# A change to a kernel

A Trainium2 kernel in raw Bass. Each change is traced through the code before it is run; then its result is given, and at the end why.

## The inputs

From the reference program:

~~~python
kernel_name = 'mk_xattn_ffn_d2_seqx_r8_52d185'
~~~

The reference program's inputs, by name, type and shape:

~~~text
x: float32 [4, 256, 256]
ctx_512: float32 [4, 256, 64]
mask_SxS2_bk1: bool [256, 256]
mask_BxS2_bf0: bool [4, 256]
L0_xattn_Wq: float32 [2048, 256]
L0_xattn_w_kc_q: float32 [16, 128, 192]
L0_xattn_w_kc_kv: float32 [16, 128, 64]
L0_xattn_W_qr: float32 [16, 192, 64]
L0_xattn_W_kr: float32 [16, 64, 64]
L0_xattn_Wo: float32 [256, 2048]
L0_ffn_w_fc: float32 [1024, 256]
L0_ffn_w_proj: float32 [256, 1024]
L1_xattn_Wq: float32 [64, 64]
L1_xattn_bq: float32 [64]
L1_xattn_Wk: float32 [64, 64]
L1_xattn_bk: float32 [64]
L1_ffn_w_router: float32 [256]
L1_ffn_b_router: float32 []
L1_ffn_norm1_w: float32 [256]
L1_ffn_wv: float32 [256, 256]
L1_ffn_bv: float32 [256]
L1_ffn_wo: float32 [256, 256]
L1_ffn_norm2_w: float32 [256]
L1_ffn_w_gate: float32 [256, 704]
L1_ffn_w_up: float32 [256, 704]
L1_ffn_w_down: float32 [704, 256]
~~~

## The kernel

This version passes the check below. Parts that the changes do not touch are left out, as marked.

~~~python
from contextlib import ExitStack
import concourse.bass as bass
from concourse import mybir
ALU = mybir.AluOpType
ACT = mybir.ActivationFunctionType
AX = mybir.AxisListType.X
F32 = mybir.dt.float32
F32R = mybir.dt.float32r
BF16 = mybir.dt.bfloat16
U16 = mybir.dt.uint16
U8 = mybir.dt.uint8
ABSMAX = bass.bass_isa.ReduceOp.absmax
P = 128
B, S, D = 4, 256, 256
TOK = B * S
NT = TOK // P
DK = D // P
H, K, DC, DCQ, R = 16, 128, 64, 192, 64
PAIRS = H // 2
RT = 2 * DCQ // P
CH = 512
FF0 = 4 * D
# ... lines 23 to 27 left out
MASKED = -1.5e38
NUNIT = 2 * B
SLOTS = 12
OUT_BANK = (0, 7, 2, 1, 3, 4, 5, 6)
EARLY = 3
PREPS = 4
PROBS = 3
QK_AFTER = (4, 6, 11, 13)
QSTEPS = 2 * RT
ALLQ = PAIRS * QSTEPS
GROUPS = 2 * PAIRS
HALF = DCQ // 2
Q_BANK = (0, 1, 3, 4, 5, 6)
PIECE = 512
W8_PIECES = 2 * DK * FF0 // PIECE
C_WQ = 0
C_KCQ = C_WQ + 2 * D
C_KCKV = C_KCQ + 2 * DCQ
C_WO = C_KCKV + 2 * DC
C_QR = C_WO + 2 * D
C_KR = C_QR + 2 * DCQ
BLOB = C_KR + P
NBLOB = 2
A_ID = 0
A_CT = A_ID + P
A_ST = A_CT + S
A_CN = A_ST + S
A_SN = A_CN + 2 * DC
CA = A_SN + 2 * DC
B_CQ = 0
B_SQ = B_CQ + RT * S
CB = B_SQ + RT * S
M_N1, M_N2, M_BV, M_BQ, M_BK, M_BR = 0, 2, 4, 6, 7, 8
CM = 9
def build(nc, x, ctx_t, ctx_n, blob, const_a, const_b, wq1_t, wk1_t, attn_mask, key_mask,
          w_fc_t, w_proj_t, small, w_router, wv_t, wo, w_gate, w_up, w_down, out):
    with ExitStack() as ctx:
        def sb(name, shape, dt=F32):
            return ctx.enter_context(nc.sbuf_tensor(name, shape, dt))
        def sem(name):
            return ctx.enter_context(nc.semaphore(name))
# ... lines 69 to 85 left out
        sm = sb("sm", [P, CM])
        wfc8 = sb("wfc8", [P, DK, FF0], BF16)
        wpr8 = sb("wpr8", [P, FT0, D], BF16)
        bf_m = sb("bf_m", [P, 2, TOK], BF16)
        ident16 = sb("ident16", [P, P], BF16)
# ... lines 91 to 117 left out
        with ExitStack() as loop_only:
            def part(name, shape, dt=F32R):
                return loop_only.enter_context(nc.sbuf_tensor(name, shape, dt))
# ... lines 121 to 130 left out
        wvs = sb("wvs", [P, DK, D])
        wos = sb("wos", [P, DK, D])
# ... lines 133 to 157 left out
        wvo = cb[:, 0:DK * D].rearrange("p (a b) -> p a b", a=DK)
        bvo = cb[:, DK * D:(DK + 1) * D]
        bvb = cb[:, (DK + 1) * D:(DK + 1) * D + DK * P].rearrange("p (a b) -> p a b", a=DK)
        bank = [ctx.enter_context(nc.psum_tensor(f"bank{i}", [P, 512], F32)) for i in range(8)]
        pq, pu, pT, pW = bank[0], bank[2], bank[4], bank[7]
        pS, pV = [bank[1], bank[3]], [bank[5], bank[6]]
        def fold_bank(f, i):
            return bank[i] if f == 0 and i < 3 else pW
        d_x, d_ca, d_cb, d_ctx, d_small, d_mask = (sem(n) for n in
                                                    ("d_x", "d_ca", "d_cb", "d_ctx", "d_small", "d_mask"))
        d_router, d_x2 = sem("d_router"), sem("d_x2")
        d_blob = [sem(f"d_blob{i}") for i in range(NBLOB)]
        d_wqk1, d_fc, d_pr, d_ffn1, d_wvo, d_out = (sem(n) for n in
                                                    ("d_wqk1", "d_fc", "d_pr", "d_ffn1", "d_wvo", "d_out"))
# ... lines 172 to 184 left out
        rot_ready, joined, rope_high = sem("rot_ready"), sem("joined"), sem("rope_high")
# ... lines 186 to 193 left out
        wmax_here, wscale_ready, wcast_ready, w8_ready = (sem(n) for n in
                                                         ("wmax_here", "wscale_ready", "wcast_ready", "w8_ready"))
# ... lines 196 to 207 left out
        vo_ready, vo_copied = sem("vo_ready"), sem("vo_copied")
        bvb_ready, wgu_ready = sem("bvb_ready"), sem("wgu_ready")
        res_ready, h_ready, ssq_ready = sem("res_ready"), sem("h_ready"), sem("ssq_ready")
        h2_ready = sem("h2_ready")
        gate_ready, silu_ready, act_ready = sem("gate_ready"), sem("silu_ready"), sem("act_ready")
        down_ready, y_ready, base_ready = sem("down_ready"), sem("y_ready"), sem("base_ready")
# ... lines 214 to 217 left out
        def w_view(f, start, n, parts=2):
            return wb[f % NBLOB][:, start:start + parts * n].rearrange("p (h n) -> p h n", h=parts)
        def w1_parts_of(w, i, folded):
            quarters = folded[:, 0:2 * DCQ].rearrange("p (u n) -> p u n", u=2)
            return ((w[:, i, 0:2 * P].rearrange("p (u n) -> p u n", u=2), quarters[:, :, 0:P]),
                    (w[:, i, 2 * P:3 * P].rearrange("p (u n) -> p u n", u=2), quarters[:, :, P:DCQ]))
        def w8_piece(j):
            half, lo = j // (W8_PIECES // 2), j % (W8_PIECES // 2) * PIECE
            dst = (wfc8, wpr8)[half][:].rearrange("p a b -> p (a b)")
            return half, (wst, wst2)[half][:, lo:lo + PIECE], dst[:, lo:lo + PIECE], \
                bf_m[:].rearrange("p a t -> p (a t)")[:, j % 4 * PIECE:(j % 4 + 1) * PIECE]
        def q_bank(m):
            return bank[Q_BANK[m]] if m < QSTEPS else pq
        def rots(n):
            if n == 1:
                return [cT[:, PAIRS - 3 + i, :].rearrange("p (a s) -> p a s", a=2) for i in range(3)]
            return [rot_low[:], rot_up[:], rot_z[:]]
        def hbuf(t):
            return big[:, 0:2, :].rearrange("p a (t d) -> p (a t) d", d=D)[:, t, :]
        def atbuf(t):
            return big[:, 2:4, :].rearrange("p a (t d) -> p (a t) d", d=D)[:, t, :]
        def res_bank(t):
            return bank[t]
        def silu(n):
            return tails[0][:, n % 2, 0, :]
        def gatedT(ft, lo, n):
            m = min(P, FF1 - ft * P)
            return [tails[0][:, 0, 1:3, :], tails[0][:, 1, 1:3, :], tails[1][:, 0, 0:2, :], tails[1][:, 1, 0:2, :],
                    big[:, 4:5, :].rearrange("p a (b s) -> p (a b) s", b=2),
                    big[:, 5:6, :].rearrange("p a (b s) -> p (a b) s", b=2)][ft][0:m, lo // CH, lo % CH:lo % CH + n]
        block = ctx.enter_context(nc.Block())
        @block.sync
        def _(sp):
            x_v = x.rearrange("(t p) d -> p t d", p=P)
            sp.dma_start(xs[:, 0:4, :], x_v[:, 0:4, :]).then_inc(d_x, 16)
            sp.dma_start(xs[:, 4:8, :], x_v[:, 4:8, :]).then_inc(d_x2, 16)
            sp.dma_start(ca[:], const_a).then_inc(d_ca, 16)
            sp.dma_start(wb[0], blob[0]).then_inc(d_blob[0], 16)
            sp.dma_start(cb[:], const_b).then_inc(d_cb, 16)
            sp.dma_start(wb[1], blob[1]).then_inc(d_blob[1], 16)
            sp.dma_start(ctxT[:], ctx_t.rearrange("p (a t) -> p a t", a=2)).then_inc(d_ctx, 16)
            sp.dma_start(ctxn, ctx_n.rearrange("(t p) d -> p t d", p=P)).then_inc(d_ctx, 16)
            sp.dma_start(sm[:], small).then_inc(d_small, 16)
            sp.wait_ge(turned, 4)
            sp.dma_start(wst.rearrange("p (k f) -> p k f", k=DK),
                         w_fc_t.rearrange("(k p) f -> p k f", p=P)).then_inc(d_fc, 16)
            sp.wait_ge(kv_ready, 1)
            sp.dma_start(wst2.rearrange("p (k f) -> p k f", k=FT0),
                         w_proj_t.rearrange("(k p) f -> p k f", p=P)).then_inc(d_pr, 16)
            for f in range(NBLOB, PAIRS):
                sp.wait_ge(prep_ready, PREPS * (f - NBLOB + 1))
                sp.dma_start(wb[f % NBLOB], blob[f]).then_inc(d_blob[f % NBLOB], 16)
            sp.wait_ge(prep_ready, PREPS * PAIRS)
            sp.dma_start(wg, w_gate.rearrange("(k p) f -> p k f", p=P)).then_inc(d_ffn1, 16)
            sp.dma_start(wu, w_up.rearrange("(k p) f -> p k f", p=P)).then_inc(d_ffn1, 16)
            sp.wait_ge(scores_ready, NUNIT * PAIRS)
            sp.dma_start(ctx1[:], ctx_t[0:HK1, 0:TOK]).then_inc(ctx1_here, 16)
            sp.dma_start(wqk1[:, 0, :], wq1_t).then_inc(d_wqk1, 16)
            sp.dma_start(wqk1[:, 1, :], wk1_t).then_inc(d_wqk1, 16)
            sp.dma_start(mA[:], attn_mask.rearrange("(a p) s -> p a s", p=P)).then_inc(d_mask, 16)
            sp.dma_start(mK[:].rearrange("p b s -> p (b s)"),
                         key_mask.rearrange("(o b) s -> o (b s)", o=1).to_broadcast([P, TOK])).then_inc(d_mask, 16)
            sp.dma_start(wvs[:], wv_t.rearrange("(k p) f -> p k f", p=P)).then_inc(d_wvo, 16)
            sp.dma_start(wos[:], wo.rearrange("(k p) f -> p k f", p=P)).then_inc(d_wvo, 16)
            sp.dma_start(wr[:], w_router.rearrange("(o d) -> o d", o=1).to_broadcast([P, D])).then_inc(d_router, 16)
            full = FF1 // P
            sp.dma_start(wd[:, 0:full, :],
                         w_down[0:full * P, :].rearrange("(k p) f -> p k f", p=P)).then_inc(d_ffn1, 16)
            sp.dma_start(wd[0:FF1 - full * P, full, :], w_down[full * P:FF1, :]).then_inc(d_ffn1, 16)
            out_v = out.rearrange("(t p) d -> p t d", p=P)
            for t in range(NT):
                sp.wait_ge(y_ready, t + 1)
                sp.dma_start(out_v[:, t, :], qk1[:, t, :]).then_inc(d_out, 16)
            sp.wait_ge(d_out, 16 * NT)
        @block.gpsimd
        def _(pool):
            steps = [0]
            def in_order(ins):
                steps[0] += 1
                ins.then_inc(pool_step, 1)
                pool.wait_ge(pool_step, steps[0])
            def power(n, a, b, o):
                pool.wait_ge(variance_ready, n)
                pool.tensor_tensor(o, a, b, ALU.pow).then_inc(power_ready, 1)
# ... lines 302 to 307 left out
            def turn_keys(i, tab):
                t = ca[:, tab:tab + S].unsqueeze(1).to_broadcast([P, B, S])
                cv = ctxT[:, i, :].rearrange("p (b s) -> p b s", b=B)
                pool.tensor_tensor(cv, cv, t, ALU.mult).then_inc(kv_turned, 1)
            def join(n, z):
                pool.wait_ge(rot_ready, RT * n + 2 + z)
                low, up, rz = rots(n)
                if z:
                    pool.tensor_tensor(rz[:, 0, :], rz[:, 0, :], rz[:, 1, :], ALU.add).then_inc(joined, 1)
                else:
                    pool.tensor_tensor(low, low, up, ALU.add).then_inc(joined, 1)
            def norm_probs(n):
                pool.wait_ge(sum_turned, n + 1)
                p = prob[n % PROBS]
                pool.tensor_tensor(p[:], p[:], rinv[:, n % PROBS, :].unsqueeze(2).to_broadcast([P, 2, S]),
                                   ALU.mult).then_inc(normed, 1)
# ... lines 324 to 341 left out
            in_order(ins)
            in_order(pool.tensor_tensor(kv_rows, kv_rows, kt.rearrange("p b a d -> p (b a) d"), ALU.add))
            pool.memset(ones, 1.0)
            pool.memset(pad, 0.0).then_inc(kva_ready, 1)
            join(1, 1)
            for it in range(1, PAIRS + 1):
                for slot in range(SLOTS):
                    m = QSTEPS * it + slot // 2
                    if 2 <= slot <= NUNIT + 1:
                        norm_probs(NUNIT * (it - 1) + slot - 2)
                    if slot % 2 == 1 and m < ALLQ and m % RT:
                        join(m // RT, m % RT - 1)
            pool.wait_ge(d_mask, 32)
            in_order(pool.tensor_scalar(ktmp[:].rearrange("p (b s) -> p b s", b=B), mK[:], MASKED, None,
                                        ALU.mult))
            for b in range(B):
                mb = mbias[:, 2 * b:2 * b + 2, :]
                kb = ktmp[:, b * S:(b + 1) * S].unsqueeze(1).to_broadcast([P, 2, S])
                in_order(pool.tensor_scalar(mb, mA[:], MASKED, None, ALU.mult))
                ins = pool.tensor_tensor(mb, mb, kb, ALU.add)
            ins.then_inc(mbias_ready, 1)
            pool.wait_ge(d_small, 16)
            pool.wait_ge(rot_ready, ALLQ)
            for k in range(DK):
                in_order(pool.memset(bvb[:, k, :], 1.0))
                ins = pool.tensor_scalar(bvb[:, k, :], bvb[:, k, :], sm[:, M_BV + k:M_BV + k + 1], None, ALU.mult)
            ins.then_inc(bvb_ready, 1)
            def scale_rows(w):
                for k in range(DK):
                    ins = pool.tensor_scalar(w[:, k, :], w[:, k, :], sm[:, M_N2 + k:M_N2 + k + 1], None, ALU.mult)
                ins.then_inc(wgu_ready, 1)
            pool.wait_ge(d_ffn1, 64)
            scale_rows(wg)
            power(2, c_ve[:], minus_half[:], c_y[:])
            pool.wait_ge(inv_ready, 1)
            for t in range(NT):
                pool.tensor_scalar(xn[:, t, :], xs[:, t, :], negmean[:, t:t + 1], xscale[:, t:t + 1],
                                   ALU.add, ALU.mult).then_inc(v_ready, 1)
            scale_rows(wu)
            def powers(n, gr):
                lo, hi = gr * NT // 2, (gr + 1) * NT // 2
                power(n, c_ve[:, lo:hi], minus_half[:, lo:hi], c_y[:, lo:hi])
            for n, gr in ((3, 0), (4, 1), (5, 0), (6, 0), (7, 0), (8, 1), (9, 1), (10, 1)):
                powers(n, gr)
            pool.wait_ge(norm_ready, 3 * NT)
            pool.tensor_tensor(qk1[:], xs[:], xn[:], ALU.add).then_inc(base_ready, 1)
        @block.scalar
        def _(act):
            def turned_copy(first, dst, done, parts):
                for n, i in enumerate(parts):
                    act.wait_ge(turned, first + n + 1)
                    act.copy(dst[:, i % 2, (i // 2) * CH:(i // 2 + 1) * CH], bank[4 + i][:]).then_inc(done, 1)
            def fold_copy(f, i):
                pW = fold_bank(f, i)
                act.wait_ge(prep_ready, PREPS * f + i + 1)
                if i < 2:
                    for to, src in w1_parts_of(w1[f % 2][0], i, pW):
                        ins = act.copy(to, src)
                    ins.then_inc(w1_high, 1)
                elif i == 2:
                    act.copy(wqk[f % 2][0][:], pW[:, 0:RT * P]).then_inc(wqk_high, 1)
                else:
                    act.copy(wkvo[:, f, :], pW[:, 0:D]).then_inc(wkvo_ready, 1)
            fold_copy(0, 0)
            fold_copy(0, 1)
# ... lines 407 to 409 left out
            def rope_high_xy(n):
                act.wait_ge(joined, 2 * n + 1)
                if n >= 2:
                    act.wait_ge(u_ready, RT * (n - 2) + 2)
                act.copy(qr[n % 2][0][:, 0:2, :], rots(n)[0]).then_inc(rope_high, 1)
            def rope_high_z(n):
                act.wait_ge(joined, 2 * n + 2)
                if n >= 2:
                    act.wait_ge(u_ready, RT * (n - 2) + 3)
                act.copy(qr[n % 2][0][:, 2, :], rots(n)[2][:, 0, :]).then_inc(rope_high, 1)
            def u_copy(n):
                act.wait_ge(u_ready, RT * (n + 1))
                if n >= 2:
                    act.wait_ge(scores_ready, NUNIT // 2 * (n - 1))
                for h in range(2):
                    lo, hi = h * DC, (h + 1) * DC
                    ins = act.copy(uT[n % 2][lo:hi, h, :], pu[lo:hi, :])
                ins.then_inc(u_high, 1)
# ... lines 428 to 432 left out
            act.wait_ge(kv_ready, 1)
            act.copy(kvT[0][:], ktmp[:]).then_inc(kv_high, 1)
            rope_high_xy(1)
            u_copy(0)
            fold_copy(1, 2)
            fold_copy(1, 3)
            for it in range(1, PAIRS + 1):
                f, g = it, it - 1
                for slot in range(SLOTS):
                    m = QSTEPS * it + slot // 2
                    if 4 <= slot <= NUNIT + 3:
                        n = NUNIT * g + slot - 4
                        act.wait_ge(probsT_ready, n + 1)
                        if n >= 2:
                            act.wait_ge(pv_ready, n - 1)
                        act.copy(probT[n % 2][:].rearrange("p a s -> p (a s)"), pT[:]).then_inc(probsT_copied, 1)
                    if 1 <= slot <= NUNIT:
                        n = NUNIT * g + slot - 1
# ... lines 451 to 466 left out
                    if f + 1 < PAIRS and slot in (2, 4, 6, 8):
                        fold_copy(f + 1, slot // 2 - 1)
                    if 3 <= it < 3 + W8_PIECES // 2 and slot in (0, 11):
                        j = 2 * (it - 3) + slot // 11
                        half, src, _, step = w8_piece(j)
                        act.wait_ge(wscale_ready, 1)
                        if j >= 4:
                            act.wait_ge(w8_ready, j - 3)
                        act.activation(step, src, ACT.Abs, scale=wsi20[:, half:half + 1])
                        act.activation(src, src, ACT.Copy, scale=wsi[:, half:half + 1]).then_inc(wcast_ready, 1)
            def step_sizes(c):
                for t in range(4 * c, 4 * c + 4):
                    act.wait_ge(v_ready, t + 1)
                    act.activation(steps_x[:, t, :], xn[:, t, :], ACT.Abs, scale=2.0 ** 20).then_inc(m_ready, 1)
            def x8T_copies(c):
                act.wait_ge(x8T_ready, c + 1)
                for k in range(DK):
                    act.copy(x8T[:, k, c * CH:(c + 1) * CH],
                             bank[4 + 2 * c + k][:].bitcast(BF16)[:, 0:CH]).then_inc(x8T_copied, 1)
            def z_square(n):
                c, ft = n // FT0, n % FT0
                act.wait_ge(z_copied, n + 1)
                r = relu[:, ft, c * CH:(c + 1) * CH]
                act.activation(r, r, ACT.Square).then_inc(z2_ready, 1)
            act.wait_ge(d_small, 16)
            for i in range(2):
                for c in range(2):
                    n = 2 * i + c
                    act.wait_ge(qk_ready, n + 1)
                    act.activation(proj1[:, i, c * CH:(c + 1) * CH], bank[4 + n][0:HK1, :], ACT.Identity,
                                   bias=sm[0:HK1, M_BQ + i:M_BQ + i + 1]).then_inc(qk_copied, 1)
            step_sizes(0)
            step_sizes(1)
            x8T_copies(0)
            x8T_copies(1)
            for n in range(2 * FT0):
                z_square(n)
                if n in QK_AFTER:
                    b = QK_AFTER.index(n)
                    act.wait_ge(qk_ready, 4 + b + 1)
                    act.activation(qk1[:, 2 * b:2 * b + 2, :].rearrange("p a s -> p (a s)"), bank[4 + b][:], ACT.Copy,
                                   scale=float(HK1) ** -0.5).then_inc(qk_copied, 1)
            act.wait_ge(hscale_ready, 1)
            act.wait_ge(w8_ready, W8_PIECES)
            act.wait_ge(mbias_ready, 1)
            act.wait_ge(z2_ready, 2 * FT0)
            for t in range(NT):
                r = relu[:, :, t * P:(t + 1) * P]
                if t >= 3:
                    act.wait_ge(h8_ready, t - 2)
                m = hm[t % 3].rearrange("p (f s) -> p f s", f=FT0)
                act.activation(m, r, ACT.Copy, scale=sc[:, 1:2])
                v = hv[t % 3].rearrange("p (f s) -> p f s", f=FT0)
                act.activation(v, r, ACT.Copy, scale=sc[:, 0:1]).then_inc(square_ready, 1)
            for k in range(DK):
                act.wait_ge(vo_ready, k + 1)
                act.activation(wvo[:, k, :], bank[k][:, 0:D], ACT.Copy,
                               scale=sm[:, M_N1 + k:M_N1 + k + 1]).then_inc(vo_copied, 1)
            act.wait_ge(vo_ready, 3)
            act.copy(bvo, bank[2][:, 0:D]).then_inc(vo_copied, 1)
            def softmax(c):
                act.wait_ge(gated_ready, c + 1)
                for t in range(4 * c, 4 * c + 4):
                    act.activation(xn[:, t, :], xn[:, t, :], ACT.Exp, bias=c_m[:, t:t + 1],
                                   accum_out=ssq[:, t:t + 1]).then_inc(soft_ready, 1)
            softmax(0)
            turned_copy(4, tailT, turned_copied, (0, 1))
            def h_squares(c):
                for t in range(4 * c, 4 * c + 4):
                    act.wait_ge(h_ready, t + 1)
                    act.activation(mbias[:, t, :], hbuf(t), ACT.Square, accum_out=ssq[:, t:t + 1]).then_inc(ssq_ready, 1)
            h_squares(0)
# ... lines 539 to 553 left out
        def _(dve):
            steps = [0]
            def in_order(ins):
                steps[0] += 1
                ins.then_inc(dve_step, 1)
                dve.wait_ge(dve_step, steps[0])
            def newton(n, o, lo=0, hi=NT):
                y, w, ve = c_y[:, lo:hi], c_t[:, lo:hi], c_ve[:, lo:hi]
                dve.wait_ge(power_ready, n)
                in_order(dve.tensor_tensor(w, y, y, ALU.mult))
                in_order(dve.tensor_tensor(w, w, ve, ALU.mult))
                in_order(dve.tensor_scalar(w, w, -0.5, 1.5, ALU.mult, ALU.add))
                in_order(dve.tensor_tensor(o[:, lo:hi], y, w, ALU.mult))
            def aggregate(n, lo=0, hi=NT):
                for t in range(lo, hi):
                    ins = dve.bn_aggr(mv[:, t, :], stats[:, t, :])
                in_order(ins)
                dve.tensor_scalar(c_ve[:, lo:hi], mv[:, lo:hi, 1], 1e-5, None, ALU.add).then_inc(variance_ready, 1)
                dve.wait_ge(variance_ready, n)
            def statistics(n):
                aggregate(n)
                newton(n, rstd)
            def normalise(t):
                return dve.tensor_scalar(xn[:, t, :], xs[:, t, :], mv[:, t, 0:1], rstd[:, t:t + 1],
                                         ALU.subtract, ALU.mult)
            def w1_low(f, i):
                dve.wait_ge(w1_high, 2 * f + i + 1)
                for (to, src), (high, _) in zip(w1_parts_of(w1[f % 2][1], i, fold_bank(f, i)),
                                                w1_parts_of(w1[f % 2][0], i, fold_bank(f, i))):
                    ins = dve.tensor_tensor(to, src, high.bitcast(F32), ALU.subtract)
                ins.then_inc(w1_parts, 1)
            def wqk_low(f):
                dve.wait_ge(wqk_high, f + 1)
                dve.tensor_tensor(wqk[f % 2][1][:], fold_bank(f, 2)[:, 0:RT * P], wqk[f % 2][0][:].bitcast(F32),
                                  ALU.subtract).then_inc(wqk_parts, 1)
            def turned_low(i):
                dst = (i % 2, slice((i // 2) * CH, (i // 2 + 1) * CH))
                dve.wait_ge(turned_high, i + 1)
                dve.tensor_tensor(xnT[1][:, dst[0], dst[1]], bank[4 + i][:], xnT[0][:, dst[0], dst[1]].bitcast(F32),
                                  ALU.subtract).then_inc(turned_copied, 1)
            def tokens(ap):
                return ap.rearrange("p (b s) -> p b s", b=2)
            def angles(tab, r, lo=0, hi=P):
                return tab[lo:hi, r, :].unsqueeze(1).to_broadcast([hi - lo, 2, S])
            def rope(m):
# ... lines 599 to 610 left out
                else:
# ... lines 612 to 614 left out
                    for lo, to in ((0, DC), (DC, 0)):
                        ins = dve.tensor_tensor(tokens(rz[to:to + DC, 1, :]), tokens(src[lo:lo + DC, :]),
                                                angles(sinq, 2, lo, lo + DC), ALU.mult)
                ins.then_inc(rot_ready, 1)
            def rope_lows(n, half):
                dve.wait_ge(rope_high, 2 * n + half + 1)
                r = slice(0, 2) if half == 0 else slice(2, 3)
                src = rots(n)[0] if half == 0 else rots(n)[2][:, 0:1, :]
                dve.tensor_tensor(qr[n % 2][1][:, r, :], src, qr[n % 2][0][:, r, :].bitcast(F32),
                                  ALU.subtract).then_inc(rope_low, 1)
# ... lines 625 to 632 left out
            dve.wait_ge(d_ca, 16)
            dve.tensor_copy(ident16[:], ident).then_inc(ident16_ready, 1)
            for i in range(2):
                w1_low(0, i)
# ... lines 637 to 642 left out
            def u_low(n):
                dve.wait_ge(u_high, n + 1)
                for h in range(2):
                    lo, hi, other = h * DC, (h + 1) * DC, (1 - h) * DC
                    ins = dve.tensor_tensor(uT[n % 2][other:other + DC, h, :], pu[lo:hi, :],
                                            uT[n % 2][lo:hi, h, :].bitcast(F32), ALU.subtract)
                ins.then_inc(u_copied, 1)
# ... lines 650 to 666 left out
            for it in range(1, PAIRS + 1):
                f, g = it, it - 1
                for slot in range(SLOTS):
                    m = QSTEPS * it + slot // 2
                    if 1 <= slot <= NUNIT:
# ... lines 672 to 675 left out
                        dve.tensor_reduce(negmax[:, n % 2, :], pS[n % 2][:].rearrange("p (a s) -> p a s", a=2), AX, ALU.max,
                                          negate=True).then_inc(max_ready, 1)
                    if 2 <= slot <= NUNIT + 1:
                        n = NUNIT * g + slot - 2
# ... lines 680 to 706 left out
                    if it == 2 and slot == 10:
                        dve.wait_ge(wmax_turned, 1)
                        in_order(dve.tensor_reduce(wcol[:], pW[:, 0:P], AX, ALU.max))
                        dve.tensor_scalar(wdiag[:], ident[:, 0:2], wcol[:], None, ALU.mult).then_inc(wdiag_ready, 1)
                    if it == 3 and slot == 0:
                        dve.wait_ge(wmax_here, 1)
                        in_order(dve.tensor_scalar(ws[:], pW[:, P:P + 2], 1.0 / FP8_MAX, 1e-6, ALU.mult, ALU.max))
                        in_order(dve.reciprocal(wsi[:], ws[:]))
                        dve.tensor_scalar(wsi20[:], wsi[:], 2.0 ** 20, None, ALU.mult).then_inc(wscale_ready, 1)
                    if 3 <= it < 4 + W8_PIECES // 2 and slot in (1, 3):
                        j = 2 * (it - 3) - (slot == 1)
                        if 0 <= j < W8_PIECES:
# ... lines 719 to 722 left out
                            dve.scalar_tensor_tensor(out=dst, in0=step, scalar=1.5 * 2.0 ** 14, in1=src,
                                                     op0=ALU.max, op1=ALU.subtract).then_inc(w8_ready, 1)
            for t in range(NT):
                dve.wait_ge(attn_ready, t + 1)
# ... lines 727 to 747 left out
            in_order(dve.reciprocal(sc[:, 3:4], sc[:, 2:3]))
            dve.wait_ge(w8_ready, W8_PIECES)
            dve.tensor_scalar(xscale[:], rstd[:], sc[:, 3:4], None, ALU.mult).then_inc(inv_ready, 1)
            for t in range(NT):
                dve.wait_ge(m_ready, t + 1)
# ... lines 753 to 779 left out
            def x2_tile(t):
                dve.wait_ge(mlp_ready, t + 1)
                dve.scalar_tensor_tensor(out=xs[:, t, :], in0=bank[4 + t % 4][:, 0:D], scalar=sc[:, 2:3],
                                         in1=xs[:, t, :], op0=ALU.mult, op1=ALU.add).then_inc(x2_ready, 1)
                dve.wait_ge(x2_ready, t + 1)
                return dve.bn_stats(stats[:, t, :], xs[:, t, :])
            half = NT // 2
            groups = ((0, half), (half, NT))
            def gate_scores(gr):
                for t in range(*groups[gr]):
                    dve.scalar_tensor_tensor(out=xn[:, t, :], in0=xs[:, t, :], scalar=mv[:, t, 0:1], in1=qk1[:, t, :],
                                             op0=ALU.subtract, op1=ALU.mult).then_inc(norm_ready, 1)
            def mask_scores(gr):
                lo, hi = groups[gr]
                newton(3 + gr, rstd, lo, hi)
                dve.wait_ge(norm_ready, NT + hi)
                for t in range(lo, hi):
                    ins = dve.scalar_tensor_tensor(out=xn[:, t, :], in0=xn[:, t, :], scalar=rstd[:, t:t + 1],
                                                   in1=mbias[:, t, :], op0=ALU.mult, op1=ALU.add)
                in_order(ins)
            def largest(gr):
                lo, hi = groups[gr]
                dve.tensor_reduce(c_m[:, lo:hi], xn[:, lo:hi, :], AX, ALU.max, negate=True).then_inc(gated_ready, 1)
            def x3_tiles(gr):
                lo, hi = groups[gr]
                dve.wait_ge(soft_ready, hi)
                in_order(dve.reciprocal(c_r[:, lo:hi], ssq[:, lo:hi]))
                for t in range(lo, hi):
                    dve.scalar_tensor_tensor(out=xs[:, t, :], in0=xn[:, t, :], scalar=c_r[:, t:t + 1],
                                             in1=xs[:, t, :], op0=ALU.mult, op1=ALU.add).then_inc(x3_ready, 1)
                for t in range(lo, hi):
                    dve.wait_ge(x3_ready, t + 1)
                    ins = dve.bn_stats(stats[:, t, :], xs[:, t, :])
                in_order(ins)
                aggregate(5 + 3 * gr, lo, hi)
            def norm_tiles(gr):
                lo, hi = groups[gr]
                newton(5 + 3 * gr, rstd, lo, hi)
                for t in range(lo, hi):
                    normalise(t).then_inc(norm_ready, 1)
                in_order(dve.tensor_tensor(c_ve[:, lo:hi], rstd[:, lo:hi], rstd[:, lo:hi], ALU.mult))
                in_order(dve.tensor_tensor(c_ve[:, lo:hi], c_ve[:, lo:hi], mv[:, lo:hi, 1], ALU.mult))
                dve.tensor_scalar(c_ve[:, lo:hi], c_ve[:, lo:hi], 1e-6, None, ALU.add).then_inc(variance_ready, 1)
            def h_tiles(gr):
                newton(6 + 3 * gr, r1, *groups[gr])
                dve.wait_ge(vo_copied, 3)
                dve.wait_ge(norm_ready, 2 * NT + groups[gr][1])
                for t in range(*groups[gr]):
                    dve.wait_ge(res_ready, t + 1)
                    in_order(dve.scalar_tensor_tensor(out=atbuf(t), in0=res_bank(t)[:, 0:D], scalar=r1[:, t:t + 1],
                                                      in1=bvo, op0=ALU.mult, op1=ALU.add))
                    dve.tensor_tensor(hbuf(t), atbuf(t), xn[:, t, :], ALU.add).then_inc(h_ready, 1)
            def h_square(gr):
                lo, hi = groups[gr]
                dve.wait_ge(ssq_ready, hi)
                dve.tensor_scalar(c_ve[:, lo:hi], ssq[:, lo:hi], 1.0 / D, 1e-6, ALU.mult,
                                  ALU.add).then_inc(variance_ready, 1)
            def h2_tiles(gr):
                lo, hi = groups[gr]
                dve.wait_ge(variance_ready, 7 + 3 * gr)
                newton(7 + 3 * gr, r2, lo, hi)
                for t in range(lo, hi):
                    dve.tensor_scalar(hbuf(t), hbuf(t), r2[:, t:t + 1], None, ALU.mult).then_inc(h2_ready, 1)
            for t in range(NT + 2):
                if t < NT:
# ... lines 845 to 905 left out
        def _(pe):
            def turn(n, src, ready, per, parts):
                for i in parts:
                    c, k = i // 2, i % 2
                    for t in range(4):
                        if k == 0:
                            pe.wait_ge(ready, per + 4 * c + t + 1)
                        ins = pe.transpose(bank[4 + i][:, t * P:(t + 1) * P], src(4 * c + t)[:, k * P:(k + 1) * P], ident)
                    ins.then_inc(turned, 1)
            def product(o, a, b, start, stop):
                pe.matmul(o, a[0], b[0], start=start, stop=False)
                pe.matmul(o, a[0], b[1], start=False, stop=False)
                return pe.matmul(o, a[1], b[0], start=False, stop=stop)
# ... lines 919 to 948 left out
            def latent_q(m):
# ... lines 950 to 954 left out
                if m > QSTEPS:
                    pe.wait_ge(rot_ready, m)
                elif m == QSTEPS:
                    pe.wait_ge(rot_ready, 1)
                for k in range(DK):
                    ins = product(q_bank(m)[:], [w[:, k, r * P:(r + 1) * P] for w in w1[f % 2]],
                                  [w[:, k, c * CH:(c + 1) * CH] for w in xnT], k == 0, k == DK - 1)
                ins.then_inc(q_ready, 1)
            def latent_u(n, r):
                f = n // 2
                pe.wait_ge(rope_low, 2 * n + r // 2 + 1)
                if r == 0:
                    pe.wait_ge(wqk_parts, f + 1)
                    if n:
                        pe.wait_ge(u_copied, n)
                product(pu[:], [w[:, r * P:(r + 1) * P] for w in wqk[f % 2]],
                        [w[:, r, :] for w in qr[n % 2]], r == 0, r == RT - 1).then_inc(u_ready, 1)
            def scores(g, k):
# ... lines 973 to 977 left out
                else:
                    pe.wait_ge(rot_ready, 2 + n)
                for st in range(2):
                    at = (b % 2) * S + st * P
# ... lines 982 to 985 left out
            def turn_probs(g, k):
                n = NUNIT * g + k
                pe.wait_ge(normed, n + 1)
                if n:
                    pe.wait_ge(probsT_copied, n)
                else:
                    pe.wait_ge(rot_ready, QSTEPS)
                for lt in range(2):
                    for st in range(2):
                        ins = pe.transpose(pT[:, lt * S + st * P:lt * S + (st + 1) * P],
                                           prob[n % PROBS][:, st, lt * P:(lt + 1) * P], ident)
                ins.then_inc(probsT_ready, 1)
            def context(g, k):
                b, h = k // 2, k % 2
                n = NUNIT * g + k
                pe.wait_ge(probsT_copied, n + 1)
                if h == 0 and B * g + b >= 2:
                    pe.wait_ge(cT_copied, B * g + b - 1)
                for lt in range(2):
                    ins = pe.matmul(pV[b % 2][:, 0:S], kva[:, (2 * (2 * b + lt) + 1 - h) * DC:(2 * (2 * b + lt) + 1 - h) * DC + P],
                                    probT[n % 2][:, lt, :], start=(h == 0 and lt == 0), stop=(h == 1 and lt == 1))
                ins.then_inc(pv_ready, 1)
            def project(t, f):
                return pe.matmul(bank[OUT_BANK[t]][:, 0:D], cT[:, f, t * P:(t + 1) * P], wkvo[:, f, :],
                                 start=(f == 0), stop=(f == PAIRS - 1))
# ... lines 1011 to 1027 left out
            for it in range(1, PAIRS + 1):
                f, g = it, it - 1
                for slot in range(SLOTS):
# ... lines 1031 to 1044 left out
                    if it == PAIRS and 1 <= slot:
                        for n in range(2 * slot - 2, min(2 * slot, EARLY * (PAIRS - 1))):
                            t, pair = n // (PAIRS - 1), n % (PAIRS - 1)
                            if n == 0:
                                pe.wait_ge(cT_copied, B * (PAIRS - 1))
                                pe.wait_ge(rot_ready, ALLQ)
                                pe.wait_ge(wkvo_ready, PAIRS)
                            if t == 2:
# ... lines 1053 to 1064 left out
                    if it == 2 and slot == 11:
                        pe.wait_ge(wdiag_ready, 1)
                        pe.matmul(pW[:, P:P + 2], ones, wdiag[:], start=True, stop=True).then_inc(wmax_here, 1)
                    if 3 <= slot <= NUNIT + 2:
                        turn_probs(g, slot - 3)
            pe.wait_ge(wkvo_ready, PAIRS)
            for t in range(NT):
                pe.wait_ge(cT_copied, B * (PAIRS - 1) + t // 2 + 1)
                if t == EARLY:
                    pe.wait_ge(probs_ready, NUNIT * PAIRS)
                    pe.wait_ge(probsT_copied, NUNIT * PAIRS)
                for f in range(PAIRS):
                    if t >= EARLY or f == PAIRS - 1:
                        ins = project(t, f)
                ins.then_inc(attn_ready, 1)
            pe.wait_ge(x1_ready, NT)
            def largest_everywhere(n, w):
                pe.wait_ge(pad_ready, n)
                pe.transpose(bank[n - 1][:, 0:P], pad, ident).then_inc(turned_max, 1)
                pe.wait_ge(cast_ready, n)
                pe.matmul(bank[n + 1][:, 0:w], ones, cast[:, 0:w], start=True, stop=True).then_inc(everywhere, 1)
            def turn_x8(c):
                for t in range(4 * c, 4 * c + 4):
                    pe.wait_ge(x8_ready, t + 1)
                    for k in range(DK):
                        ins = pe.transpose(bank[4 + 2 * c + k][:].bitcast(BF16)[:, t % 4 * P:(t % 4 + 1) * P],
                                           x8[:, t, k * P:(k + 1) * P], ident16[:])
                ins.then_inc(x8T_ready, 1)
            def expand(n):
                c, ft = n // FT0, n % FT0
                if ft == 0:
                    pe.wait_ge(x8T_copied, 2 * c + 2)
                if n >= 4:
                    pe.wait_ge(z_copied, n - 3)
                for k in range(DK):
                    ins = pe.matmul(bank[n % 4][:], wfc8[:, k, ft * P:(ft + 1) * P],
                                    x8T[:, k, c * CH:(c + 1) * CH], start=(k == 0), stop=(k == DK - 1))
                ins.then_inc(z_ready, 1)
            pe.wait_ge(d_wqk1, 32)
            pe.wait_ge(ctx1_here, 16)
            for i in range(2):
                for c in range(2):
                    pe.matmul(bank[4 + 2 * i + c][0:HK1, :], wqk1[:, i, :], ctx1[:, c * CH:(c + 1) * CH],
                              start=True, stop=True).then_inc(qk_ready, 1)
            largest_everywhere(1, 2)
            pe.wait_ge(qk_copied, 4)
            pe.wait_ge(ident16_ready, 1)
            turn_x8(0)
            turn_x8(1)
            pe.wait_ge(w8_ready, W8_PIECES)
            pe.wait_ge(inv_ready, 1)
            for n in range(2 * FT0):
                expand(n)
                if n + 2 in QK_AFTER:
                    b = QK_AFTER.index(n + 2)
                    if b == 2:
                        pe.wait_ge(x8T_copied, 4)
                    for a in range(2):
                        t = 2 * b + a
                        ins = pe.matmul(bank[4 + b][:, a * S:(a + 1) * S], proj1[:, 0, t * P:(t + 1) * P],
                                        proj1[:, 1, b * S:(b + 1) * S], start=True, stop=True)
                    ins.then_inc(qk_ready, 1)
            largest_everywhere(2, 4)
            pe.wait_ge(qk_copied, 8)
            pe.wait_ge(d_wvo, 32)
            pe.wait_ge(hscale_ready, 1)
            for m in range(DK):
                for k in range(DK):
                    ins = pe.matmul(bank[m][:, 0:D], wvs[:, k, m * P:(m + 1) * P], wos[:, k, :],
                                    start=(k == 0), stop=(k == DK - 1))
                ins.then_inc(vo_ready, 1)
            pe.wait_ge(bvb_ready, 1)
            for k in range(DK):
                ins = pe.matmul(bank[2][:, 0:D], bvb[:, k, :], wos[:, k, :], start=(k == 0), stop=(k == DK - 1))
            ins.then_inc(vo_ready, 1)
            for t in range(NT):
                pe.wait_ge(h8_ready, t + 1)
                if t >= 4:
                    pe.wait_ge(x2_ready, t - 3)
                for ft in range(FT0):
                    ins = pe.matmul(bank[4 + t % 4][:, 0:D], h8[:, ft, t * P:(t + 1) * P], wpr8[:, ft, :],
                                    start=(ft == 0), stop=(ft == FT0 - 1))
                ins.then_inc(mlp_ready, 1)
            def turn_norm(c):
                turn(1, lambda t: xn[:, t, :], norm_ready, 2 * NT, (2 * c, 2 * c + 1))
            def attend(c):
                pe.wait_ge(turned_copied, 6 + 4 * c)
                for t in range(4 * c, 4 * c + 4):
                    for k in range(DK):
                        ins = pe.matmul(res_bank(t)[:, 0:D], tailT[:, k, t * P:(t + 1) * P], wvo[:, k, :],
                                        start=(k == 0), stop=(k == DK - 1))
                    ins.then_inc(res_ready, 1)
            pe.wait_ge(x2_ready, NT)
            pe.wait_ge(vo_copied, 3)
            turn_norm(0)
            attend(0)
            pe.wait_ge(wgu_ready, 2)
            turn(2, hbuf, h2_ready, 0, (0, 1))
            pe.wait_ge(h_ready, 4)
            for n in range(2 * FT1):
                c, ft = n // FT1, n % FT1
                if ft == 0:
                    pe.wait_ge(turned_copied, 8 + 4 * c)
                m = min(P, FF1 - ft * P)
                if n >= 2:
                    pe.wait_ge(act_ready, n - 1)
                for w, bk in ((wg, bank[2 * (n % 2)]), (wu, bank[2 * (n % 2) + 1])):
                    for k in range(DK):
                        ins = pe.matmul(bk[0:m, :], w[:, k, ft * P:ft * P + m], tailT[:, k, c * CH:(c + 1) * CH],
                                        start=(k == 0), stop=(k == DK - 1))
                ins.then_inc(gate_ready, 1)
# ... lines 1176 to 1179 left out
                if n == 4:
                    turn(2, hbuf, h2_ready, 0, (2, 3))
            for t in range(NT):
                pe.wait_ge(act_ready, FT1 * (t // 4 + 1))
# ... lines 1184 to 1194 left out
    def sincos(dim):
        expo = np.arange(0, dim, 2, dtype=np.float32) / np.float32(dim)
        inv = (1 / (10000.0 ** expo.astype(np.float64)).astype(np.float32)).astype(np.float32)
        f = np.repeat(np.arange(S, dtype=np.float32)[:, None] * inv[None, :], 2, axis=1).astype(np.float64)
        return np.sin(f).astype(np.float32), np.cos(f).astype(np.float32)
# ... lines 1200 to 1213 left out
def kernel(x, ctx_512, mask_SxS2_bk1, mask_BxS2_bf0, L0_xattn_Wq, L0_xattn_w_kc_q, L0_xattn_w_kc_kv,
# ... lines 1215 to 1224 left out
    def paired(w):
        return w.reshape(PAIRS, 2, w.shape[1], w.shape[2]).transpose(0, 2, 1, 3).reshape(PAIRS, w.shape[1], -1)
    wq = paired(a(L0_xattn_Wq).reshape(H, K, D))
    wo_t = paired(a(L0_xattn_Wo).T.reshape(H, K, D))
    def diagonal(w):
        heads = w.reshape(PAIRS, 2, w.shape[1], w.shape[2])
        o = np.zeros((PAIRS, 2, w.shape[1], 2, w.shape[2]), np.float32)
        for h in range(2):
            o[:, h, :, h, :] = heads[:, h]
        return o.reshape(PAIRS, 2 * w.shape[1], 2 * w.shape[2])
# ... lines 1235 to 1258 left out
    args = {name: nc.dram_tensor(f"in_{name}", v.shape, mybir.dt.from_np(v.dtype), kind="ExternalInput").ap()
            for name, v in arrays.items()}
    out = nc.dram_tensor("out", (TOK, D), F32, kind="ExternalOutput").ap()
# ... lines 1262 to 1265 left out
~~~

## The check

Each version is built for the chip and then run in the instruction-level simulator with its race detector on. The run must end, and the outputs must be finite and agree with the reference within bounds. A version can fail by a data race, a semaphore race, a deadlock, NaN or inf, wrong values, a read of memory that it has not written, or a refusal by the build. The simulator fills memory that was never written with NaN and refuses most reads of bytes that still belong to an earlier tile. The race detector takes semaphore waits and drains, with what follows from them, as order. Queue order serves between TensorE's matmuls and transposes, except in the row-tile case below; on another engine it does not order a compute instruction's write after an earlier compute instruction's read, whatever the distance. It also counts as data races, when nothing orders them, two engines on one PSUM bank and 32-partition quadrant, reads included; two matmuls from different row tiles of one tiling mode into one bank and quadrant; and two Pool instructions in which different Q7 cores both read or both write the same 16 partitions, the cores being counted from each operand's start partition. A wait on an engine's compute instruction covers its earlier compute instructions. Most reads of SBUF or PSUM bytes last written under another tensor's name are refused, padding included.

## Change 1, to the kernel above

~~~diff
--- before.py
+++ after.py
@@ -238,6 +238,8 @@
             return big[:, 2:4, :].rearrange("p a (t d) -> p (a t) d", d=D)[:, t, :]
         def res_bank(t):
             return bank[t]
+        def vo_bank(i):
+            return (bank[1][:, 0:D], bank[3][:, 0:D], bank[1][:, D:2 * D])[i]
         def silu(n):
             return tails[0][:, n % 2, 0, :]
         def gatedT(ft, lo, n):
@@ -351,6 +353,12 @@
                         norm_probs(NUNIT * (it - 1) + slot - 2)
                     if slot % 2 == 1 and m < ALLQ and m % RT:
                         join(m // RT, m % RT - 1)
+            pool.wait_ge(d_small, 16)
+            pool.wait_ge(rot_ready, ALLQ)
+            for k in range(DK):
+                in_order(pool.memset(bvb[:, k, :], 1.0))
+                ins = pool.tensor_scalar(bvb[:, k, :], bvb[:, k, :], sm[:, M_BV + k:M_BV + k + 1], None, ALU.mult)
+            ins.then_inc(bvb_ready, 1)
             pool.wait_ge(d_mask, 32)
             in_order(pool.tensor_scalar(ktmp[:].rearrange("p (b s) -> p b s", b=B), mK[:], MASKED, None,
                                         ALU.mult))
@@ -360,12 +368,6 @@
                 in_order(pool.tensor_scalar(mb, mA[:], MASKED, None, ALU.mult))
                 ins = pool.tensor_tensor(mb, mb, kb, ALU.add)
             ins.then_inc(mbias_ready, 1)
-            pool.wait_ge(d_small, 16)
-            pool.wait_ge(rot_ready, ALLQ)
-            for k in range(DK):
-                in_order(pool.memset(bvb[:, k, :], 1.0))
-                ins = pool.tensor_scalar(bvb[:, k, :], bvb[:, k, :], sm[:, M_BV + k:M_BV + k + 1], None, ALU.mult)
-            ins.then_inc(bvb_ready, 1)
             def scale_rows(w):
                 for k in range(DK):
                     ins = pool.tensor_scalar(w[:, k, :], w[:, k, :], sm[:, M_N2 + k:M_N2 + k + 1], None, ALU.mult)
@@ -384,6 +386,7 @@
             for n, gr in ((3, 0), (4, 1), (5, 0), (6, 0), (7, 0), (8, 1), (9, 1), (10, 1)):
                 powers(n, gr)
             pool.wait_ge(norm_ready, 3 * NT)
+            pool.wait_ge(h2_ready, NT)
             pool.tensor_tensor(qk1[:], xs[:], xn[:], ALU.add).then_inc(base_ready, 1)
         @block.scalar
         def _(act):
@@ -495,6 +498,12 @@
                     act.wait_ge(qk_ready, n + 1)
                     act.activation(proj1[:, i, c * CH:(c + 1) * CH], bank[4 + n][0:HK1, :], ACT.Identity,
                                    bias=sm[0:HK1, M_BQ + i:M_BQ + i + 1]).then_inc(qk_copied, 1)
+            for k in range(DK):
+                act.wait_ge(vo_ready, k + 1)
+                act.activation(wvo[:, k, :], vo_bank(k), ACT.Copy,
+                               scale=sm[:, M_N1 + k:M_N1 + k + 1]).then_inc(vo_copied, 1)
+            act.wait_ge(vo_ready, 3)
+            act.copy(bvo, vo_bank(2)).then_inc(vo_copied, 1)
             step_sizes(0)
             step_sizes(1)
             x8T_copies(0)
@@ -518,12 +527,6 @@
                 act.activation(m, r, ACT.Copy, scale=sc[:, 1:2])
                 v = hv[t % 3].rearrange("p (f s) -> p f s", f=FT0)
                 act.activation(v, r, ACT.Copy, scale=sc[:, 0:1]).then_inc(square_ready, 1)
-            for k in range(DK):
-                act.wait_ge(vo_ready, k + 1)
-                act.activation(wvo[:, k, :], bank[k][:, 0:D], ACT.Copy,
-                               scale=sm[:, M_N1 + k:M_N1 + k + 1]).then_inc(vo_copied, 1)
-            act.wait_ge(vo_ready, 3)
-            act.copy(bvo, bank[2][:, 0:D]).then_inc(vo_copied, 1)
             def softmax(c):
                 act.wait_ge(gated_ready, c + 1)
                 for t in range(4 * c, 4 * c + 4):
@@ -1078,6 +1081,9 @@
                         ins = project(t, f)
                 ins.then_inc(attn_ready, 1)
             pe.wait_ge(x1_ready, NT)
+            def keep_busy(n, spare):
+                for _ in range(n):
+                    pe.matmul(bank[spare][:], ident16[:], wfc8[:, 0, 0:CH], start=True, stop=True)
             def largest_everywhere(n, w):
                 pe.wait_ge(pad_ready, n)
                 pe.transpose(bank[n - 1][:, 0:P], pad, ident).then_inc(turned_max, 1)
@@ -1085,6 +1091,8 @@
                 pe.matmul(bank[n + 1][:, 0:w], ones, cast[:, 0:w], start=True, stop=True).then_inc(everywhere, 1)
             def turn_x8(c):
                 for t in range(4 * c, 4 * c + 4):
+                    if t:
+                        keep_busy(2, 3)
                     pe.wait_ge(x8_ready, t + 1)
                     for k in range(DK):
                         ins = pe.transpose(bank[4 + 2 * c + k][:].bitcast(BF16)[:, t % 4 * P:(t % 4 + 1) * P],
@@ -1106,13 +1114,27 @@
                 for c in range(2):
                     pe.matmul(bank[4 + 2 * i + c][0:HK1, :], wqk1[:, i, :], ctx1[:, c * CH:(c + 1) * CH],
                               start=True, stop=True).then_inc(qk_ready, 1)
+            pe.wait_ge(d_wvo, 32)
+            for m in range(DK):
+                for k in range(DK):
+                    ins = pe.matmul(vo_bank(m), wvs[:, k, m * P:(m + 1) * P], wos[:, k, :],
+                                    start=(k == 0), stop=(k == DK - 1))
+                ins.then_inc(vo_ready, 1)
             largest_everywhere(1, 2)
+            pe.wait_ge(bvb_ready, 1)
+            pe.wait_ge(vo_copied, 1)
+            for k in range(DK):
+                ins = pe.matmul(vo_bank(2), bvb[:, k, :], wos[:, k, :], start=(k == 0), stop=(k == DK - 1))
+            ins.then_inc(vo_ready, 1)
+            pe.wait_ge(w8_ready, W8_PIECES)
+            pe.wait_ge(vo_copied, 2)
+            keep_busy(10, 3)
             pe.wait_ge(qk_copied, 4)
             pe.wait_ge(ident16_ready, 1)
             turn_x8(0)
             turn_x8(1)
-            pe.wait_ge(w8_ready, W8_PIECES)
             pe.wait_ge(inv_ready, 1)
+            pe.wait_ge(vo_copied, 3)
             for n in range(2 * FT0):
                 expand(n)
                 if n + 2 in QK_AFTER:
@@ -1126,18 +1148,11 @@
                     ins.then_inc(qk_ready, 1)
             largest_everywhere(2, 4)
             pe.wait_ge(qk_copied, 8)
-            pe.wait_ge(d_wvo, 32)
             pe.wait_ge(hscale_ready, 1)
-            for m in range(DK):
-                for k in range(DK):
-                    ins = pe.matmul(bank[m][:, 0:D], wvs[:, k, m * P:(m + 1) * P], wos[:, k, :],
-                                    start=(k == 0), stop=(k == DK - 1))
-                ins.then_inc(vo_ready, 1)
-            pe.wait_ge(bvb_ready, 1)
-            for k in range(DK):
-                ins = pe.matmul(bank[2][:, 0:D], bvb[:, k, :], wos[:, k, :], start=(k == 0), stop=(k == DK - 1))
-            ins.then_inc(vo_ready, 1)
+            keep_busy(10, 3)
             for t in range(NT):
+                if t:
+                    keep_busy(6, 3)
                 pe.wait_ge(h8_ready, t + 1)
                 if t >= 4:
                     pe.wait_ge(x2_ready, t - 3)
@@ -1155,10 +1170,11 @@
                                         start=(k == 0), stop=(k == DK - 1))
                     ins.then_inc(res_ready, 1)
             pe.wait_ge(x2_ready, NT)
-            pe.wait_ge(vo_copied, 3)
+            keep_busy(50, 3)
             turn_norm(0)
             attend(0)
             pe.wait_ge(wgu_ready, 2)
+            keep_busy(18, 7)
             turn(2, hbuf, h2_ready, 0, (0, 1))
             pe.wait_ge(h_ready, 4)
             for n in range(2 * FT1):
~~~

### Trace

1. Hunks in order.
 - `vo_bank(i)`: bank 1 columns 0:256, bank 3 columns 0:256, bank 1 columns 256:512.
 - Pool: the `bvb` block moves ahead of the mask block; `wait_ge(h2_ready, NT)` is added before the `base_ready` add.
 - ACT: the three vo copies (to `wvo`, `bvo` in `cb`) move between the `proj1` copies and `step_sizes(0)`.
 - PE: `keep_busy(n, spare)` writes a whole bank from `ident16` and `wfc8[:, 0, 0:CH]`; `turn_x8` calls it on bank 3.
 - PE: the vo products move before and after `largest_everywhere(1, 2)`; waits on `w8_ready` 8, `vo_copied` 2 and `vo_copied` 3 appear; `keep_busy(10, 3)`.
 - PE: the old vo block goes, with its waits; `keep_busy(10, 3)` and `keep_busy(6, 3)` enter the down projection.
 - PE: `vo_copied` 3 before `turn_norm(0)` goes; `keep_busy(50, 3)` and `keep_busy(18, 7)` enter.

2. Does the first vo product overwrite a bank still being read? Banks 1 and 3 last held `OUT_BANK[3]` and `OUT_BANK[4]`. `pe.wait_ge(x1_ready, NT)` precedes, and x1 consumes these banks on DVE. The earlier uses as `pS` precede these projections. `wvs` and `wos` are covered by `d_wvo` 32, whose wait moved with the block. Closed.

3. Half-bank sharing. m=0 writes bank 1 columns 0:256 with start on k=0, stop on k=1, `vo_ready`=1. m=1 does bank 3, `vo_ready`=2. ACT reads bank 1 at `vo_ready` 1, giving `vo_copied`=1. `vo_bank(2)` shares bank 1, and the Trainium skill's PSUM page says a first matmul clears bits of the whole 2 KiB bank but not data, and that two engines on one bank and quadrant collide even at disjoint columns. PE waits `vo_copied` 1 before that product, so the ACT read is over; the first group is finished, so cleared bits harm nothing. ACT may then be reading bank 3 for k=1, a different bank.

4. `largest_everywhere(1, 2)` between them writes bank 0 (transpose) and bank 2 (matmul). Neither is bank 1 or 3, so the ACT reads do not meet it.

5. Can the waits form a cycle? PE issues the qk products (`qk_ready` 4), vo 1 and 2, then needs `pad_ready` and `cast_ready` from DVE. ACT passes four qk copies, then vo copies 1 and 2, then waits `vo_ready` 3. PE reaches the third product after `bvb_ready` and `vo_copied` 1. `bvb_ready` comes from Pool after `d_small` and `rot_ready` 48, neither needing this part of PE or ACT. The second statistics step needs Pool's `power(2, ...)`, which waits on `d_mask` and `d_ffn1` 64, whose last DMAs are queued behind `scores_ready`. `inv_ready` and then `v_ready` need nothing from ACT's `step_sizes`. ACT starts `step_sizes` after `vo_ready` 3, feeding `m_ready`, x8 and `turn_x8`. DVE lines 727 to 747 are left out, but the printed edges have no cycle.

6. ACT writes `cb` columns 0:768 earlier than before. `cb` held the rope tables. `vo_ready` follows PE's `x1_ready` wait, which follows every rope on DVE. `bvb` at columns 768:1024 is disjoint from `wvo` (0:512) and `bvo` (512:768). Pool's write of `bvb` keeps its own `rot_ready` ALLQ wait, and `sm` its `d_small` wait. Each k's memset is `in_order` before the multiply; `bvb_ready` on the last covers the earlier one. Other views of `cb` may sit in left-out lines; nothing printed shows one.

7. Mask block later: `mbias_ready` is still waited by ACT before the `hm` copies, and its increment now follows the `bvb` work. No printed consumer of `bvb_ready` relied on the mask block. `v_ready` on Pool still comes after it.

8. First `keep_busy(10, 3)`: operands are bf16, 128 by 128 stationary, 512 columns moving, one fp32 bank, legal. `w8_ready` 8 (W8_PIECES = 2·2·1024/512 = 8) covers `wfc8`; increments occur in the pair loop, so it can be met. Is `ident16` unguarded, since `ident16_ready` is waited only afterwards? DVE's `tensor_copy` into it is far before x1, and `x1_ready` on DVE covers earlier instructions; `w8_ready` does too. Ordered. Bank 3's last reader is ACT's k=1 copy, closed by `wait_ge(vo_copied, 2)`.

9. `turn_x8`: t=1..7 each put two matmuls in bank 3; transposes go to banks 4 to 7 after `qk_copied` 4. Nobody reads bank 3 there. `expand(0)` uses bank 0, `expand(1)` bank 1: ACT's read of `vo_bank(2)` is closed by `wait_ge(vo_copied, 3)`. `expand(3)` overwrites bank 3 with start on k=0, in PE order. Bank 2 was read by DVE ahead of `inv_ready`.

10. `largest_everywhere(2, 4)` writes bank 1 and then bank 3 columns 0:4, which DVE reads for the h scale. The new `keep_busy(10, 3)` overwrites bank 3 straight after `wait_ge(hscale_ready, 1)`. Would DVE read bank 3 again after that increment? The old code touched banks 0 to 2 here, not 3, so this is new exposure. The DVE lines 753 to 779 are left out. ACT consumes `sc[:, 0:1]` and `sc[:, 1:2]` upon this semaphore, so the values derived from bank 3 must already be in SBUF for those; `sc[:, 2:3]`, used by `x2_tile`, is not shown. This stays a small open risk.

11. Down projection: outputs use banks 4 to 7, `keep_busy(6, 3)` only bank 3; `x2_tile` reads 4 to 7. `wfc8` is now read after expansion. It is its own `sb` tensor; a later reuse through a view would be in left-out lines, none is printed. `hbuf`, `silu` and `gatedT` lie in `big` and `tails`, declared elsewhere.

12. `keep_busy(50, 3)` precedes `attend(0)`, whose t=3 overwrites bank 3 with start; DVE reads it only after `res_ready` 4. The removed `vo_copied` 3 wait was already passed before `expand`, so `wvo` is ready, and banks 0 to 2 have had their DVE reads before `hscale_ready`.

13. `keep_busy(18, 7)`: bank 7 was read by `x2_tile(3)` and `x2_tile(7)`, closed by `wait_ge(x2_ready, NT)`. `turn_norm(0)` used banks 4 and 5. Printed lines put nothing into bank 7 before this; the second-half turns come later, in order on PE.

14. Pool's `h2_ready` 8 wait: `h2_tiles` needs powers 7 and 10, both issued before this wait. It would hang only if DVE waited on `base_ready` before `h2_tiles(1)`. The add writes `qk1`, which SP stores from at `y_ready`, so its consumer likely comes after all of h2; lines 845 to 905 are left out. Likely safe.

15. Weighing: no printed line yields a fault. The riskiest new access is bank 3 being overwritten after the second scale, closed as far as visible by `wait_ge(hscale_ready, 1)`; next is the shared bank 1, closed by `wait_ge(vo_copied, 1)`. The forecast is a pass.

Verdict before the run: it passes the check (chance of passing: 86 in 100).

### Result

The version passed the check. It also gave the right result on a Trainium2 chip.

## Why change 1 passed

A near version failed with a data race:

~~~text
PsumBankConflict: PSUM bank conflict (core 0): PE WRITE(bank3) and the earlier Activation READ(bank3) both use PSUM bank 3, partitions 0-31, and nothing orders them: the earlier instruction is Activation instruction #331 and engine PE is only synchronized with Activation instructions through #330.
Prior Instruction I-1112 : ACT Activation wait:S[vo_ready]>=2 out=[dt.float32@cb_set+256:[[1536, 128], [1, 256]]] in=[dt.float32@bank3_set:[[512, 128], [1, 256]], 0, dt.float32@sm_set+1:[[9, 128], [1, 1]], 0] func=ActivationFunctionType.Copy  update:S[vo_copied]++1
[cut]
~~~

From that version to this one:

~~~diff
--- before.py
+++ after.py
@@ -1128,4 +1128,5 @@
             ins.then_inc(vo_ready, 1)
             pe.wait_ge(w8_ready, W8_PIECES)
+            pe.wait_ge(vo_copied, 2)
             keep_busy(10, 3)
             pe.wait_ge(qk_copied, 4)
~~~

The easiest place to break is bank 3. `vo_bank(1)` puts the second product there, ACT reads it with the `k=1` copy into `wvo`, and `keep_busy(10, 3)` then overwrites the whole bank. `pe.wait_ge(vo_copied, 1)` covers only the first copy, from bank 1. `pe.wait_ge(w8_ready, W8_PIECES)` reports DVE's cast work in the pair loop and orders neither of these two ACT copies.

`pe.wait_ge(vo_copied, 2)` ahead of `keep_busy(10, 3)` orders the overwrite after the second read.

The near version lacks only that line. Its message names I-1112, the ACT copy at `cb_set+256` from `bank3_set` with `wait:S[vo_ready]>=2`, which is the `k=1` copy. PE was synchronized with ACT only through #330, and the read is #331. The message prints no id for the PE write. As the first bank 3 write after that product, it is likely in `keep_busy(10, 3)`.

The deciding rule, in both the message and the Trainium skill's PSUM page, is that TensorE and ScalarE must not use one bank and quadrant unordered. Bank 1 is also shared, and `pe.wait_ge(vo_copied, 1)` and `pe.wait_ge(vo_copied, 3)` close its reads. The kernel before the change read these products from banks 0 to 2, with no `keep_busy`, and held `turn_norm(0)` and the `attend(0)` writes of those banks behind `vo_copied` 3.

The trace in hindsight. The forecast was right. Step 8 decided it, naming ACT's `k=1` copy as bank 3's last reader and `wait_ge(vo_copied, 2)` as the closing line. Steps 3 and 9 close bank 1 in the same way. 

Step 5 leaned on left-out DVE lines 727 to 747, step 10 on 753 to 779, step 14 on 845 to 905. Steps 6 and 11 left unseen views of `cb` and `wfc8` open, and step 12's DVE reads of banks 0 to 2 rest on unprinted lines. The simulator pass settles these as clean under the checker, including the absence of a cycle. The stated run on a Trainium2 chip gave the right result.

To carry over. When filler matmuls are added that write a spare PSUM bank, list that bank's last reader on another engine and check that the wait value before the filler counts that very read, not only an earlier one.
